# Key inverse RMS in the attention preparation stage: reciprocal and square root on VectorE and ScalarE in place of the GpSimd power, with its semaphores renumbered

A Trainium2 kernel in raw Bass, reviewed for correctness before it was run.

## The reference

~~~python
import numpy as np
import jax
import jax.numpy as jnp
def _softmax(x, axis=-1):
    return jax.nn.softmax(x, axis=axis)
def _gelu(x):
    return jax.nn.gelu(x, approximate=True)
def _silu(x):
    return jax.nn.silu(x)
def _sigmoid(x):
    return jax.nn.sigmoid(x)
def _layernorm(x, axis=-1, eps=1e-05):
    m = jnp.mean(x, axis=axis, keepdims=True)
    v = jnp.var(x, axis=axis, keepdims=True)
    return (x - m) / jnp.sqrt(v + eps)
def _scatter_add(tgt, idx, src, axis=0):
    return tgt.at[idx].add(src)
def _segment_sum(src, seg, n):
    return jax.ops.segment_sum(src, seg, n)
kernel_name = 'mk_xattn_ffn_d2_seqx_r4_8605e3'
def setup_inputs(seed: int=0):
    np.random.seed(seed)
    _w = jnp.asarray
    def _rec_inputs():
        import jax
        import jax.numpy as jnp
        _rk = jax.random.key(seed)
        x = -0.0003929 + 0.9999 * jax.random.normal(jax.random.fold_in(_rk, 1), (4, 512, 512), jnp.float32)
        _lenS = 512 - jax.random.randint(jax.random.fold_in(_rk, 7), (4,), 0, max(1, 512 // 4) + 1, jnp.int32)
        _lenS2 = 64 - jax.random.randint(jax.random.fold_in(_rk, 8), (4,), 0, max(1, 64 // 4) + 1, jnp.int32)
        _ctx_1024P = jax.random.normal(jax.random.fold_in(_rk, 11), (4, 16, 256), jnp.float32)
        _ctx_1024c = jax.random.dirichlet(jax.random.fold_in(_rk, 511), 0.3 * jnp.ones((16,), jnp.float32), (4, 64))
        _ctx_1024t = jnp.einsum('bsk,bkd->bsd', _ctx_1024c, _ctx_1024P)
        _ctx_1024t = _ctx_1024t * jax.lax.rsqrt(jnp.mean(jnp.square(_ctx_1024t)) + 1e-12) * 0.953939
        ctx_1024 = -0.000494167 + 1.00018 * (_ctx_1024t + 0.3 * jax.random.normal(jax.random.fold_in(_rk, 611), (4, 64, 256), jnp.float32))
        _validS = jnp.arange(512)[None, :] < _lenS[:, None]
        _validS2 = jnp.arange(64)[None, :] < _lenS2[:, None]
        _causal = jnp.tril(jnp.ones((512, 512), dtype=bool))
        mask_BxS2_bf1 = jnp.ones((4, 64), dtype=bool)
        return (x, ctx_1024, mask_BxS2_bf1)
    x, ctx_1024, mask_BxS2_bf1 = _rec_inputs()
    def _L0_xattn_setup():
        import jax, jax.numpy as jnp
        import numpy as np
        N_HEADS = 16
        N_KV_HEADS = 8
        HEAD_DIM = 128
        D_TEXT = 512
        D_VISION = 256
        GROUPS = N_HEADS // N_KV_HEADS
        key = jax.random.key(seed)
        ks = jax.random.split(key, 6)
        B, T_text, T_vis = (4, 512, 144)
        text_hidden = jax.random.normal(ks[0], (B, T_text, D_TEXT), dtype=jnp.float32)
        vision_tokens = jax.random.normal(ks[1], (B, T_vis, D_VISION), dtype=jnp.float32)
        vision_mask = jnp.ones((B, T_vis), dtype=bool)
        s = 0.02
        Wq = jax.random.normal(ks[2], (D_TEXT, N_HEADS * HEAD_DIM), dtype=jnp.float32) * s
        Wk = jax.random.normal(ks[3], (D_VISION, N_KV_HEADS * HEAD_DIM), dtype=jnp.float32) * s
        Wv = jax.random.normal(ks[4], (D_VISION, N_KV_HEADS * HEAD_DIM), dtype=jnp.float32) * s
        Wo = jax.random.normal(ks[5], (N_HEADS * HEAD_DIM, D_TEXT), dtype=jnp.float32) * s
        return {'text_hidden': text_hidden, 'vision_tokens': vision_tokens, 'vision_mask': vision_mask, 'Wq': Wq, 'Wk': Wk, 'Wv': Wv, 'Wo': Wo}
    _L0_xattn_all = _L0_xattn_setup()
    _L0_xattn_in = {k: v for k, v in _L0_xattn_all.items() if k in ('Wq', 'Wk', 'Wv', 'Wo')}
    del _L0_xattn_all
    def _L0_ffn_setup():
        import jax, jax.numpy as jnp
        import numpy as np
        TOP_K = 2
        key = jax.random.key(seed)
        ks = jax.random.split(key, 6)
        B, S, H, F, E = (1, 512, 512, 352, 8)
        Fs = 2 * F
        std = jnp.float32(0.02)
        return {'hidden_states': jax.random.normal(ks[0], (B, S, H), jnp.float32), 'gate_weight': jax.random.normal(ks[1], (E, H), jnp.float32) * std, 'gate_up_weights': jax.random.normal(ks[2], (E, 2 * F, H), jnp.float32) * std, 'down_weights': jax.random.normal(ks[3], (E, H, F), jnp.float32) * std, 'shared_gate_up': jax.random.normal(ks[4], (2 * Fs, H), jnp.float32) * std, 'shared_down': jax.random.normal(ks[5], (H, Fs), jnp.float32) * std}
    _L0_ffn_all = _L0_ffn_setup()
    _L0_ffn_in = {k: v for k, v in _L0_ffn_all.items() if k in ('gate_weight', 'gate_up_weights', 'down_weights', 'shared_gate_up', 'shared_down')}
    del _L0_ffn_all
    def _L1_xattn_setup():
        import jax, jax.numpy as jnp
        import numpy as np
        EPS = 1e-05
        def rmsnorm(x, g, eps=EPS):
            var = jnp.mean(jnp.square(x), axis=-1, keepdims=True)
            return x * jax.lax.rsqrt(var + eps) * g
        key = jax.random.key(seed)
        ks = jax.random.split(key, 8)
        B, Sq, Skv = (2, 1024, 128)
        dim, cdim, H, D = (512, 256, 16, 128)
        inner = H * D
        s = lambda f: 1.0 / np.sqrt(f)
        return {'hidden_states': jax.random.normal(ks[0], (B, Sq, dim), jnp.float32), 'encoder_hidden_states': jax.random.normal(ks[1], (B, Skv, cdim), jnp.float32), 'Wq': jax.random.normal(ks[2], (dim, inner), jnp.float32) * s(dim), 'Wk': jax.random.normal(ks[3], (cdim, inner), jnp.float32) * s(cdim), 'Wv': jax.random.normal(ks[4], (cdim, inner), jnp.float32) * s(cdim), 'Wo': jax.random.normal(ks[5], (inner, dim), jnp.float32) * s(inner), 'gq': jnp.ones((D,), jnp.float32), 'gk': jnp.ones((D,), jnp.float32)}
    _L1_xattn_all = _L1_xattn_setup()
    _L1_xattn_in = {k: v for k, v in _L1_xattn_all.items() if k in ('Wq', 'Wk', 'Wv', 'Wo', 'gq', 'gk')}
    del _L1_xattn_all
    def _L1_ffn_setup():
        import jax, jax.numpy as jnp
        import numpy as np
        E = 8
        K = 2
        C = 512
        I = 352
        IS = I * 2
        B, T = (2, 512)
        key = jax.random.key(seed)
        ks = jax.random.split(key, 9)
        s = 0.02
        return {'x': jax.random.normal(ks[0], (B, T, C), dtype=jnp.float32), 'gate_w': jax.random.normal(ks[1], (E, C), dtype=jnp.float32) * s, 'w1': jax.random.normal(ks[2], (E, I, C), dtype=jnp.float32) * s, 'w2': jax.random.normal(ks[3], (E, I, C), dtype=jnp.float32) * s, 'w3': jax.random.normal(ks[4], (E, C, I), dtype=jnp.float32) * s, 'sw1': jax.random.normal(ks[5], (IS, C), dtype=jnp.float32) * s, 'sw2': jax.random.normal(ks[6], (IS, C), dtype=jnp.float32) * s, 'sw3': jax.random.normal(ks[7], (C, IS), dtype=jnp.float32) * s}
    _L1_ffn_all = _L1_ffn_setup()
    _L1_ffn_in = {k: v for k, v in _L1_ffn_all.items() if k in ('gate_w', 'w1', 'w2', 'w3', 'sw1', 'sw2', 'sw3')}
    del _L1_ffn_all
    return {'x': x, 'ctx_1024': ctx_1024, 'mask_BxS2_bf1': mask_BxS2_bf1, 'L0_xattn_Wq': _L0_xattn_in['Wq'], 'L0_xattn_Wk': _L0_xattn_in['Wk'], 'L0_xattn_Wv': _L0_xattn_in['Wv'], 'L0_xattn_Wo': _L0_xattn_in['Wo'], 'L0_ffn_gate_weight': _L0_ffn_in['gate_weight'], 'L0_ffn_gate_up_weights': _L0_ffn_in['gate_up_weights'], 'L0_ffn_down_weights': _L0_ffn_in['down_weights'], 'L0_ffn_shared_gate_up': _L0_ffn_in['shared_gate_up'], 'L0_ffn_shared_down': _L0_ffn_in['shared_down'], 'L1_xattn_Wq': _L1_xattn_in['Wq'], 'L1_xattn_Wk': _L1_xattn_in['Wk'], 'L1_xattn_Wv': _L1_xattn_in['Wv'], 'L1_xattn_Wo': _L1_xattn_in['Wo'], 'L1_xattn_gq': _L1_xattn_in['gq'], 'L1_xattn_gk': _L1_xattn_in['gk'], 'L1_ffn_gate_w': _L1_ffn_in['gate_w'], 'L1_ffn_w1': _L1_ffn_in['w1'], 'L1_ffn_w2': _L1_ffn_in['w2'], 'L1_ffn_w3': _L1_ffn_in['w3'], 'L1_ffn_sw1': _L1_ffn_in['sw1'], 'L1_ffn_sw2': _L1_ffn_in['sw2'], 'L1_ffn_sw3': _L1_ffn_in['sw3']}
def reference(x, ctx_1024, mask_BxS2_bf1, L0_xattn_Wq, L0_xattn_Wk, L0_xattn_Wv, L0_xattn_Wo, L0_ffn_gate_weight, L0_ffn_gate_up_weights, L0_ffn_down_weights, L0_ffn_shared_gate_up, L0_ffn_shared_down, L1_xattn_Wq, L1_xattn_Wk, L1_xattn_Wv, L1_xattn_Wo, L1_xattn_gq, L1_xattn_gk, L1_ffn_gate_w, L1_ffn_w1, L1_ffn_w2, L1_ffn_w3, L1_ffn_sw1, L1_ffn_sw2, L1_ffn_sw3):
    import jax
    import jax.numpy as jnp
    def _L0_xattn_ref(text_hidden, vision_tokens, vision_mask, Wq, Wk, Wv, Wo):
        import jax, jax.numpy as jnp
        import numpy as np
        N_HEADS = 16
        N_KV_HEADS = 8
        HEAD_DIM = 128
        D_TEXT = 512
        D_VISION = 256
        GROUPS = N_HEADS // N_KV_HEADS
        B, T_text, _ = text_hidden.shape
        T_vis = vision_tokens.shape[1]
        scale = jnp.float32(np.sqrt(HEAD_DIM))
        q = (text_hidden @ Wq).reshape(B, T_text, N_HEADS, HEAD_DIM).transpose(0, 2, 1, 3)
        k = (vision_tokens @ Wk).reshape(B, T_vis, N_KV_HEADS, HEAD_DIM).transpose(0, 2, 1, 3)
        v = (vision_tokens @ Wv).reshape(B, T_vis, N_KV_HEADS, HEAD_DIM).transpose(0, 2, 1, 3)
        k = jnp.repeat(k, GROUPS, axis=1)
        v = jnp.repeat(v, GROUPS, axis=1)
        scores = jnp.einsum('bhtd,bhsd->bhts', q, k) / scale
        mask = vision_mask[:, None, None, :]
        scores = jnp.where(mask, scores, -jnp.inf)
        attn = jax.nn.softmax(scores, axis=-1)
        attn = jnp.nan_to_num(attn, nan=0.0)
        out = jnp.einsum('bhts,bhsd->bhtd', attn, v)
        out = out.transpose(0, 2, 1, 3).reshape(B, T_text, N_HEADS * HEAD_DIM)
        return out @ Wo
    def _L0_ffn_ref(hidden_states, gate_weight, gate_up_weights, down_weights, shared_gate_up, shared_down):
        import jax, jax.numpy as jnp
        import numpy as np
        TOP_K = 2
        B, S, H = hidden_states.shape
        E, twoF, _ = gate_up_weights.shape
        F = twoF // 2
        T = B * S
        x = hidden_states.reshape(T, H)
        logits = x @ gate_weight.T
        scores = jax.nn.softmax(logits, axis=-1)
        topk_w, topk_idx = jax.lax.top_k(scores, TOP_K)
        combine = jnp.zeros((T, E), x.dtype).at[jnp.arange(T)[:, None], topk_idx].add(topk_w)
        gu = jnp.einsum('th,efh->tef', x, gate_up_weights)
        act = jax.nn.silu(gu[..., :F]) * gu[..., F:]
        y = jnp.einsum('tef,te,ehf->th', act, combine, down_weights)
        Fs = shared_gate_up.shape[0] // 2
        sgu = x @ shared_gate_up.T
        sact = jax.nn.silu(sgu[:, :Fs]) * sgu[:, Fs:]
        y = y + sact @ shared_down.T
        return y.reshape(B, S, H)
    def _L1_xattn_ref(hidden_states, encoder_hidden_states, Wq, Wk, Wv, Wo, gq, gk):
        import jax, jax.numpy as jnp
        import numpy as np
        EPS = 1e-05
        def rmsnorm(x, g, eps=EPS):
            var = jnp.mean(jnp.square(x), axis=-1, keepdims=True)
            return x * jax.lax.rsqrt(var + eps) * g
        B, Sq, _ = hidden_states.shape
        Skv = encoder_hidden_states.shape[1]
        D = gq.shape[0]
        H = Wq.shape[1] // D
        scale = 1.0 / np.sqrt(D)
        q = (hidden_states @ Wq).reshape(B, Sq, H, D)
        k = (encoder_hidden_states @ Wk).reshape(B, Skv, H, D)
        v = (encoder_hidden_states @ Wv).reshape(B, Skv, H, D)
        q = rmsnorm(q, gq)
        k = rmsnorm(k, gk)
        scores = jnp.einsum('bqhd,bkhd->bhqk', q, k) * scale
        attn = jax.nn.softmax(scores, axis=-1)
        out = jnp.einsum('bhqk,bkhd->bqhd', attn, v)
        out = out.reshape(B, Sq, H * D)
        return out @ Wo
    def _L1_ffn_ref(x, gate_w, w1, w2, w3, sw1, sw2, sw3):
        import jax, jax.numpy as jnp
        import numpy as np
        E = 8
        K = 2
        C = 512
        I = 352
        IS = I * 2
        B, T = (2, 512)
        Bq, Tq, Cq = x.shape
        xf = x.reshape(-1, Cq)
        logits = xf @ gate_w.T
        probs = jax.nn.softmax(logits.astype(jnp.float32), axis=-1)
        topk_p, topk_i = jax.lax.top_k(probs, K)
        comb = (jax.nn.one_hot(topk_i, E, dtype=jnp.float32) * topk_p[..., None]).sum(axis=1).astype(x.dtype)
        h1 = jnp.einsum('nc,eic->eni', xf, w1)
        h2 = jnp.einsum('nc,eic->eni', xf, w2)
        h = jax.nn.silu(h1) * h2
        eo = jnp.einsum('eni,eci->enc', h, w3)
        y = jnp.einsum('enc,ne->nc', eo, comb).reshape(Bq, Tq, Cq)
        sh = jax.nn.silu(xf @ sw1.T) * (xf @ sw2.T) @ sw3.T
        return y + sh.reshape(Bq, Tq, Cq)
    x = x + _L0_xattn_ref(_layernorm(x, axis=-1), ctx_1024, mask_BxS2_bf1, L0_xattn_Wq, L0_xattn_Wk, L0_xattn_Wv, L0_xattn_Wo)
    x = x + _L0_ffn_ref(_layernorm(x, axis=-1), L0_ffn_gate_weight, L0_ffn_gate_up_weights, L0_ffn_down_weights, L0_ffn_shared_gate_up, L0_ffn_shared_down)
    x = x + _L1_xattn_ref(_layernorm(x, axis=-1), ctx_1024, L1_xattn_Wq, L1_xattn_Wk, L1_xattn_Wv, L1_xattn_Wo, L1_xattn_gq, L1_xattn_gk)
    x = x + _L1_ffn_ref(_layernorm(x, axis=-1), L1_ffn_gate_w, L1_ffn_w1, L1_ffn_w2, L1_ffn_w3, L1_ffn_sw1, L1_ffn_sw2, L1_ffn_sw3)
    return x
_drawn_inputs = setup_inputs
def setup_inputs(seed=0):
    import zlib
    import numpy as np
    out = dict(_drawn_inputs(seed))
    spreads = {'L1_xattn_gq': (1.0, 0.6), 'L1_xattn_gk': (1.0, 0.6)}
    factors = {'L0_xattn_Wq': 7.378,
     'L0_xattn_Wk': 7.384,
     'L0_ffn_gate_weight': 6.187,
     'L0_ffn_gate_up_weights': 5.273,
     'L0_ffn_down_weights': 5.294,
     'L1_ffn_gate_w': 6.325,
     'L1_ffn_w1': 5.493,
     'L1_ffn_w2': 5.398,
     'L1_ffn_w3': 5.418,
     'L1_ffn_sw1': 8.0,
     'L1_ffn_sw2': 8.0,
     'L1_ffn_sw3': 8.0,
     'L0_ffn_shared_gate_up': 3.367,
     'L0_ffn_shared_down': 3.356}
    for name, (base, spread) in spreads.items():
        noise = np.random.default_rng([zlib.crc32(name.encode()), seed]).standard_normal(out[name].shape)
        drawn = base * np.exp(spread * noise) if base else spread * noise
        out[name] = jnp.asarray(drawn.astype(out[name].dtype))
    for name, factor in factors.items():
        out[name] = (out[name] * factor).astype(out[name].dtype)
    return out
~~~

## The kernel before

This version passed the check below.

Parts that the change does not touch are left out, as marked.

~~~python
from contextlib import ExitStack
import concourse.bass as bass
from concourse import mybir
ALU = mybir.AluOpType
ACT = mybir.ActivationFunctionType
F32 = mybir.dt.float32
F32R = mybir.dt.float32r
I32 = mybir.dt.int32
U8 = mybir.dt.uint8
AX = mybir.AxisListType.X
P = 128
B, T, D = 4, 512, 512
KC = D // P
NT = B * T // P
TB = T // P
H, DH, S, CD = 16, 128, 64, 256
HS = H * S
BS = B * S
CC = CD // P
HG = 4
NG = H // HG
NQ = HS // P
E, F = 8, 352
NJ = 2
FC = -(-F // P)
LAP = FC * P - F
MAX_BLOCKS = (2 * NT * P + E * (P - 1)) // P
EPS = 1e-5
SCALE = float(DH) ** -0.5
MASKED = -(2.0 ** 100)
STAGES = 4
def after(eng, sem, value):
    if not isinstance(value, int) or value > 0:
        eng.wait_ge(sem, value)
class Chain:
    def __init__(self, eng, sem):
        self.eng, self.sem, self.n = eng, sem, 0
    def __call__(self, ins):
        self.n += 1
        ins.then_inc(self.sem, 1)
        self.eng.wait_ge(self.sem, self.n)
def names(ctx, nc, tag):
    def sb(name, shape, dt=F32):
        return ctx.enter_context(nc.sbuf_tensor(f"{tag}_{name}", shape, dt))
    def ps(name, shape, dt=F32):
        return ctx.enter_context(nc.psum_tensor(f"{tag}_{name}", shape, dt))
    sems = []
    def sem(name):
        sems.append(nc.alloc_semaphore(f"{tag}_{name}"))
        return sems[-1]
    def release():
        if sems:
            nc.clear_and_free_semaphores(sems)
            nc.all_engine_barrier()
    ctx.callback(release)
    return sb, ps, sem
def matmul3(pe, out, hi_w, lo_w, hi_x, lo_x, start, stop):
    pe.matmul(out, hi_w, hi_x, start=start, stop=False)
    pe.matmul(out, hi_w, lo_x, start=False, stop=False)
    return pe.matmul(out, lo_w, hi_x, start=False, stop=stop)
def prep(nc, tag, kv_heads, ctx_t, wk, wv, wq_t, wo, gq, gk, mask, ident_d, a_d, v_d):
    normed = gq is not None
    rep = H // kv_heads
    GK = HG // rep
    cols = GK * DH
    with ExitStack() as ctx:
        sb, ps, sem = names(ctx, nc, tag)
        ctx_sb = sb("ctx", [P, CC, BS])
        wk_sb = sb("wk", [P, 2, CC, cols])
        wv_sb = sb("wv", [P, 2, CC, cols])
        wq_sb = sb("wq", [P, 2, HG, D])
        wo_sb = sb("wo", [P, 2, HG, D])
        kT = sb("kT", [P, 2, GK, BS])
        vT = sb("vT", [P, 2, GK, BS])
        a_st = sb("a_st", [P, 2, KC, B, HG * S])
        v_st = sb("v_st", [P, 2, 2, HG, D])
        maskcol = sb("maskcol", [P, 2])
        mask_u8 = sb("mask_u8", [P, 2], U8)
        if normed:
            gq_sb = sb("gq", [P, 1])
            gk_sb = sb("gk", [P, 1])
            g_sb = sb("g", [P, 1])
            ones = sb("ones", [P, P])
            ksq = sb("ksq", [P, GK, BS])
            krs = sb("krs", [P, GK, BS])
            power = sb("power", [P, 1])
        k_ps = ps("k_ps", [P, GK, 256])
        v_ps = ps("v_ps", [P, GK, 256])
        unit_ps = ps("unit_ps", [P, 2, 1024])
        s_ctx = sem("ctx")
        s_small = sem("small")
        s_w = [sem(f"w{i}") for i in range(2)]
        s_g = sem("g")
        s_kproj = sem("kproj")
        s_vproj = sem("vproj")
        s_sq = sem("sq")
        s_ss = sem("ss")
        s_rs = sem("rs")
        s_rsl = sem("rsl")
        s_pow = sem("pow")
        s_k = sem("k")
        s_v = sem("v")
        s_aunit = sem("aunit")
        s_vunit = sem("vunit")
        s_acopy = sem("acopy")
        s_vcopy = sem("vcopy")
        s_astored = [sem(f"astored{i}") for i in range(2)]
        s_vstored = [sem(f"vstored{i}") for i in range(2)]
        wk_v = wk.rearrange("(c p) n -> p c n", p=P)
        wv_v = wv.rearrange("(c p) n -> p c n", p=P)
        wq_v = wq_t.rearrange("(h d) n -> d h n", d=DH)
        wo_v = wo.rearrange("(h d) n -> d h n", d=DH)
        block = ctx.enter_context(nc.Block())
        @block.sync
        def _(sp):
            sp.dma_start(ctx_sb[:], ctx_t.rearrange("(c p) n -> p c n", p=P)).then_inc(s_ctx, 16)
            def load_group(g, par):
                sp.dma_start(wk_sb[:, par], wk_v[:, :, bass.ds(g * cols, cols)]).then_inc(s_w[par], 16)
                sp.dma_start(wv_sb[:, par], wv_v[:, :, bass.ds(g * cols, cols)]).then_inc(s_w[par], 16)
                sp.dma_start(wq_sb[:, par], wq_v[:, bass.ds(g * HG, HG), :]).then_inc(s_w[par], 16)
                sp.dma_start(wo_sb[:, par], wo_v[:, bass.ds(g * HG, HG), :]).then_inc(s_w[par], 16)
            load_group(0, 0)
            load_group(1, 1)
            for par in range(2):
                sp.sem_inc(s_vstored[par], 64)
            for g in range(NG):
                sp.wait_ge(s_vcopy, HG * (g + 1) + 1)
                for b in range(B):
                    sp.dma_start(v_d[b, g * HG:(g + 1) * HG].rearrange("h s n -> s h n"),
                                 v_st[(b % 2) * S:(b % 2 + 1) * S, g % 2, b // 2]).then_inc(s_vstored[g % 2], 16)
                if g + 2 < NG:
                    sp.wait_ge(s_aunit, HG * (g + 1))
                    sp.wait_ge(s_vunit, HG * (g + 1))
                    load_group(g + 2, g % 2)
            for par in range(2):
                sp.wait_ge(s_vstored[par], 64 * (NG // 2 + 1))
        @block.tensor
        def _(pe):
            pe.wait_ge(s_ctx, 16)
            if normed:
                pe.wait_ge(s_g, 1)
            def group(i, par):
                g = 2 * i + par
                pe.wait_ge(s_w[par], 64 * (i + 1))
                pe.wait_ge(s_k, g + 1)
                for h in range(GK):
                    for c in range(CC):
                        mm = pe.matmul(k_ps[:, h, 0:BS], wk_sb[:, par, c, h * DH:(h + 1) * DH], ctx_sb[:, c, :],
                                       start=(c == 0), stop=(c == CC - 1))
                mm.then_inc(s_kproj, 1)
                pe.wait_ge(s_v, g + 1)
                for h in range(GK):
                    for c in range(CC):
                        mm = pe.matmul(v_ps[:, h, 0:BS], wv_sb[:, par, c, h * DH:(h + 1) * DH], ctx_sb[:, c, :],
                                       start=(c == 0), stop=(c == CC - 1))
                mm.then_inc(s_vproj, 1)
                if normed:
                    pe.wait_ge(s_sq, 2 * (g + 1))
                    for h in range(GK):
                        mm = pe.matmul(k_ps[:, h, 0:BS], ones[:], ksq[:, h, :], start=True, stop=True)
                    mm.then_inc(s_ss, 1)
                pe.wait_ge(s_v, g + 2)
                for u in range(HG):
                    pe.wait_ge(s_vcopy, HG * g + u + 1)
                    h = u // rep
                    for p in range(2):
                        mm = pe.matmul(unit_ps[:, 0, p * 512:(p + 1) * 512], vT[:, par, h, p * P:(p + 1) * P],
                                       wo_sb[:, par, u, :], start=True, stop=True)
                    mm.then_inc(s_vunit, 1)
                    if u == 0:
                        pe.wait_ge(s_k, g + 2)
                    pe.wait_ge(s_acopy, HG * g + u + 1)
                    for c in range(KC):
                        mm = pe.matmul(unit_ps[:, 1, c * BS:(c + 1) * BS], wq_sb[:, par, u, c * P:(c + 1) * P],
                                       kT[:, par, h, :], start=True, stop=True)
                    mm.then_inc(s_aunit, 1)
            with pe.Fori(0, NG // 2) as i:
                group(i, 0)
                group(i, 1)
        @block.scalar
        def _(act):
            act.sem_inc(s_acopy, 1)
            for par in range(2):
                act.sem_inc(s_astored[par], 64)
            def group(i, par):
                g = 2 * i + par
                if normed:
                    act.wait_ge(s_sq, 2 * g + 1)
                    act.wait_ge(s_rs, g + 1)
                    act.activation(ksq[:], k_ps[:, :, 0:BS], ACT.Square).then_inc(s_sq, 1)
                act.wait_ge(s_astored[par], 64 * (i + 1))
                for u in range(HG):
                    act.wait_ge(s_aunit, HG * g + u + 1)
                    act.activation(a_st[:, par, :, :, u * S:(u + 1) * S],
                                   unit_ps[:, 1, :].rearrange("p (c b s) -> p c b s", c=KC, b=B),
                                   ACT.Copy).then_inc(s_acopy, 1)
                act.wait_ge(s_acopy, HG * (g + 1) + 1)
                for b in range(B):
                    act.dma_start(a_d[b].rearrange("p (c n) -> p c n", c=KC)[:, :, bass.ds(g * HG * S, HG * S)],
                                  a_st[:, par, :, b, :]).then_inc(s_astored[par], 16)
            with act.Fori(0, NG // 2) as i:
                group(i, 0)
                group(i, 1)
            for par in range(2):
                act.wait_ge(s_astored[par], 64 * (NG // 2 + 1))
        @block.vector
        def _(dve):
            dve.sem_inc(s_vcopy, 1)
            dve.sem_inc(s_k, 1)
            dve.sem_inc(s_v, 1)
            dve.wait_ge(s_small, 32)
            if mask is not None:
                dve.tensor_copy(maskcol[:], mask_u8[:]).then_inc(s_rsl, 1)
            else:
                dve.memset(maskcol[:], 1.0).then_inc(s_rsl, 1)
            if normed:
                dve.sem_inc(s_rs, 1)
                dve.memset(ones[:], 1.0)
                dve.tensor_tensor(g_sb[:], gq_sb[:], gk_sb[:], ALU.mult).then_inc(s_g, 1)
            def group(i, par):
                g = 2 * i + par
                dve.wait_ge(s_kproj, g + 1)
                if normed:
                    dve.tensor_scalar(kT[:, par], k_ps[:, :, 0:BS], g_sb[:, 0:1], None, ALU.mult).then_inc(s_sq, 1)
                else:
                    dve.tensor_copy(kT[:, par], k_ps[:, :, 0:BS]).then_inc(s_k, 1)
                dve.wait_ge(s_vproj, g + 1)
                dve.tensor_copy(vT[:, par], v_ps[:, :, 0:BS]).then_inc(s_v, 1)
                if normed:
                    dve.wait_ge(s_ss, g + 1)
                    dve.tensor_scalar(krs[:], k_ps[:, :, 0:BS], 1.0 / DH, EPS, ALU.mult, ALU.add).then_inc(s_rsl, 1)
                    dve.wait_ge(s_pow, g + 2)
                    dve.tensor_tensor(kT[:, par], kT[:, par], krs[:], ALU.mult).then_inc(s_rsl, 1)
                    dve.wait_ge(s_rsl, 2 * g + 3)
                    dve.sem_inc(s_rs, 1)
                    dve.sem_inc(s_k, 1)
                for u in range(HG):
                    dve.wait_ge(s_vunit, HG * g + u + 1)
                    if u == 0:
                        dve.wait_ge(s_vstored[par], 64 * (i + 1))
                        if not normed:
                            dve.wait_ge(s_rsl, 1)
                    dve.tensor_tensor(v_st[:, par, :, u, :], unit_ps[:, 0, :].rearrange("p (a n) -> p a n", a=2),
                                      maskcol[:].unsqueeze(2).to_broadcast([P, 2, D]), ALU.mult).then_inc(s_vcopy, 1)
            with dve.Fori(0, NG // 2) as i:
                group(i, 0)
                group(i, 1)
        @block.gpsimd
        def _(pool):
            if mask is not None:
                for p in range(2):
                    pool.dma_start(mask_u8[:, p:p + 1], mask[2 * p:2 * p + 2, :].rearrange("b (s o) -> (b s) o", o=1)
                                   ).then_inc(s_small, 16)
            else:
                pool.dma_start(gq_sb[:], gq.rearrange("(d o) -> d o", o=1)).then_inc(s_small, 16)
                pool.dma_start(gk_sb[:], gk.rearrange("(d o) -> d o", o=1)).then_inc(s_small, 16)
                pool.memset(power[:], -0.5).then_inc(s_pow, 1)
                pool.wait_ge(s_pow, 1)
            def group(i, par):
                g = 2 * i + par
                pool.wait_ge(s_rsl, 2 * g + 2)
                pool.tensor_tensor(krs[:], krs[:], power[:].unsqueeze(2).to_broadcast([P, GK, BS]),
                                   ALU.pow).then_inc(s_pow, 1)
            if normed:
                with pool.Fori(0, NG // 2) as i:
                    group(i, 0)
                    group(i, 1)
def moments(dve, sem, count, x, stats, mv, carrier):
    dve.bn_stats(stats, x).then_inc(sem, 1)
    dve.wait_ge(sem, count + 1)
    dve.memset(carrier, 0.0)
    dve.bn_aggr(mv, stats).then_inc(sem, 1)
    dve.wait_ge(sem, count + 2)
    dve.tensor_scalar(mv[:, 1:2], mv[:, 1:2], EPS, None, ALU.add).then_inc(sem, 1)
def attend(nc, tag, x_in, x_out, a_d, v_d, wq, mask, ident_d):
    normed = wq is not None
    with ExitStack() as ctx:
        sb, ps, sem = names(ctx, nc, tag)
        ident = sb("ident", [P, P])
        a_raw = sb("a_raw", [P, KC * HS])
        v_raw = sb("v_raw", [P, NQ * D])
        a_hi = sb("a_hi", [P, KC, HS], F32R)
        a_lo = sb("a_lo", [P, KC, HS], F32R)
        v_hi = sb("v_hi", [P, NQ, D], F32R)
        v_lo = sb("v_lo", [P, NQ, D], F32R)
        x = sb("x", [P, TB, D])
        xn = sb("xn", [P, D])
        stats = sb("stats", [P, 6])
        mv = sb("mv", [P, 2])
        carrier = sb("carrier", [P, 1])
        rstd = sb("rstd", [P, 1])
        power = sb("power", [P, 1])
        x_hi = sb("x_hi", [P, 2, KC, P], F32R)
        x_lo = sb("x_lo", [P, 2, KC, P], F32R)
        top = sb("top", [P, H])
        z = sb("z", [P, H, S])
        p_sb = sb("p", [P, H, S])
        total = sb("total", [P, H])
        recip = sb("recip", [P, H])
        p_hi = sb("p_hi", [P, NQ, P], F32R)
        p_lo = sb("p_lo", [P, NQ, P], F32R)
        y = sb("y", [P, D])
        if normed:
            wq_hi = sb("wq_hi", [P, KC, H * DH], F32R)
            wq_lo = sb("wq_lo", [P, KC, H * DH], F32R)
            qsq = sb("qsq", [P, 512])
            ssq = sb("ssq", [P, H])
            rq = sb("rq", [P, H])
        if mask is not None:
            mask_u8 = sb("mask_u8", [1, BS], U8)
            maskf = sb("maskf", [1, B, S])
            bias = sb("bias", [1, B, HS], F32R)
            one_f = sb("one_f", [1, P])
            one_row = sb("one_row", [1, P], F32R)
        xt_ps = ps("xt_ps", [P, KC, P])
        s_ps = ps("s_ps", [P, H, S])
        pt_ps = ps("pt_ps", [P, NQ, P])
        o_ps = ps("o_ps", [P, D])
        NQG = H * DH // 512
        if normed:
            q_ps = ps("q_ps", [P, 2, 512])
        s_id = sem("id")
        s_araw = sem("araw")
        s_vraw = sem("vraw")
        s_ahi = sem("ahi")
        s_alo = sem("alo")
        s_vhi = sem("vhi")
        s_vlo = sem("vlo")
        s_x = [sem(f"x{i}") for i in range(TB)]
        s_ln = sem("ln")
        s_rstd = sem("rstd")
        s_xn = sem("xn")
        s_xt = sem("xt")
        s_xhi = sem("xhi")
        s_xlo = sem("xlo")
        s_scores = sem("scores")
        s_top = sem("top")
        s_sub = sem("sub")
        s_zq = sem("zq")
        s_exp = sem("exp")
        s_sum = sem("sum")
        s_rec = sem("rec")
        s_prob = sem("prob")
        s_pt = sem("pt")
        s_phi = sem("phi")
        s_plo = sem("plo")
        s_o = sem("o")
        s_y = sem("y")
        s_store = sem("store")
        s_q = sem("q")
        s_qsq = sem("qsq")
        s_qsum = sem("qsum")
        s_rq = sem("rq")
        s_rqp = sem("rqp")
        s_wqa = sem("wqa")
        s_wqv = sem("wqv")
        s_wqhi = sem("wqhi")
        s_wqlo = sem("wqlo")
        s_mask = sem("mask")
        s_bias = sem("bias")
        block = ctx.enter_context(nc.Block())
        @block.sync
        def _(sp):
            sp.dma_start(ident[:], ident_d).then_inc(s_id, 16)
            for t in range(TB):
                sp.dma_start(x[:, t], x_in[t * P:(t + 1) * P, :]).then_inc(s_x[t], 16)
            sp.sem_inc(s_store, 16)
            if mask is not None:
                sp.dma_start(mask_u8[:], mask.rearrange("(o b) s -> o (b s)", o=1)).then_inc(s_mask, 16)
            if normed:
                for c in range(KC):
                    if c >= 2:
                        sp.wait_ge(s_wqlo, c - 1)
                    stage, landed = ((a_raw, s_wqa), (v_raw, s_wqv))[c % 2]
                    sp.dma_start(stage[:, 0:H * DH], wq[c * P:(c + 1) * P, :]).then_inc(landed, 16)
                sp.wait_ge(s_wqlo, KC)
            sp.dma_start(a_raw[:], a_d[0]).then_inc(s_araw, 16)
            sp.dma_start(v_raw[:].rearrange("p (q n) -> p q n", q=NQ),
                         v_d[0].rearrange("(q a) s n -> (a s) q n", a=2)).then_inc(s_vraw, 16)
            def batch(b, last):
                for j in range(TB):
                    if j == 0 and not last:
                        sp.wait_ge(s_alo, b + 1)
                        sp.dma_start(a_raw[:], a_d[bass.ds(b + 1, 1)].rearrange("b p n -> p (b n)")).then_inc(
                            s_araw, 16)
                        sp.wait_ge(s_vlo, b + 1)
                        sp.dma_start(v_raw[:].rearrange("p (q n) -> p q n", q=NQ),
                                     v_d[bass.ds(b + 1, 1)].rearrange("b (q a) s n -> (a s) (b q) n", a=2)
                                     ).then_inc(s_vraw, 16)
                    t = TB * b + j
                    sp.wait_ge(s_y, t + 2)
                    sp.dma_start(x_out[bass.ds(t * P, P), :], y[:]).then_inc(s_store, 16)
                    if not last:
                        sp.dma_start(x[:, j], x_in[bass.ds((t + TB) * P, P), :]).then_inc(s_x[j], 16)
            with sp.Fori(0, B - 1) as b:
                batch(b, False)
            batch(B - 1, True)
            sp.wait_ge(s_store, 16 * (NT + 1))
        @block.tensor
        def _(pe):
            def transposes(t):
                pe.wait_ge(s_xn, t + 1)
                pe.wait_ge(s_xlo, t + 1)
                for c in range(KC):
                    mm = pe.transpose(xt_ps[:, c, :], xn[:, c * P:(c + 1) * P], ident[:])
                mm.then_inc(s_xt, 1)
            def queries(t, j):
                pe.wait_ge(s_xlo, t + 2)
                for n in range(NQG):
                    pe.wait_ge(s_qsq, NQG * t + n + 1)
                    for c in range(KC):
                        mm = matmul3(pe, q_ps[:, n % 2, :], x_hi[:, j % 2, c, :], x_lo[:, j % 2, c, :],
                                     wq_hi[:, c, n * 512:(n + 1) * 512], wq_lo[:, c, n * 512:(n + 1) * 512],
                                     c == 0, c == KC - 1)
                    mm.then_inc(s_q, 1)
            def scores(t, j, b, half):
                if half == 0:
                    pe.wait_ge(s_xlo, t + 2)
                    pe.wait_ge(s_sub, t + 1)
                    if j == 0:
                        pe.wait_ge(s_alo, b + 1)
                out = s_ps[:, half * 8:(half + 1) * 8, :]
                cols = slice(half * 512, (half + 1) * 512)
                for c in range(KC):
                    mm = matmul3(pe, out, x_hi[:, j % 2, c, :], x_lo[:, j % 2, c, :], a_hi[:, c, cols],
                                 a_lo[:, c, cols], c == 0, c == KC - 1 and mask is None)
                if mask is not None:
                    mm = pe.matmul(out, one_row[:],
                                   bias[:, bass.ds(b, 1), cols].rearrange("o b n -> o (b n)"), start=False, stop=True)
                mm.then_inc(s_scores, 1)
            def prob_transposes(t):
                pe.wait_ge(s_prob, t + 1)
                pe.wait_ge(s_plo, t + 1)
                for q in range(NQ):
                    mm = pe.transpose(pt_ps[:, q, :], p_sb[:, 2 * q:2 * q + 2, :].rearrange("p a s -> p (a s)"),
                                      ident[:])
                mm.then_inc(s_pt, 1)
# ... lines 438 to 446 left out
            def step(b, j, left=TB):
                t = TB * b + j
                jn, bn = (j + 1) % TB, b + (j + 1) // TB
                if left >= 2:
                    if normed:
                        queries(t + 1, jn)
                    scores(t + 1, jn, bn, 0)
# ... lines 454 to 460 left out
            transposes(0)
            if normed:
                pe.wait_ge(s_wqlo, KC)
                queries(0, 0)
# ... lines 465 to 468 left out
            scores(0, 0, 0, 1)
            with pe.Fori(0, B - 1) as b:
                for j in range(TB):
                    step(b, j)
# ... lines 473 to 475 left out
        def _(act):
# ... lines 477 to 494 left out
            def exps(t):
                if normed:
                    act.wait_ge(s_zq, t + 1)
                else:
                    act.wait_ge(s_sub, t + 2)
                act.wait_ge(s_pt, t + 1)
                act.activation(p_sb[:], z[:], ACT.Exp, scale=1.0 if normed else SCALE).then_inc(s_exp, 1)
            def split_p(t):
                act.wait_ge(s_pt, t + 2)
                act.wait_ge(s_o, t + 1)
                act.activation(p_hi[:], pt_ps[:], ACT.Copy).then_inc(s_phi, 1)
            def step(b, j, left=TB):
                t = TB * b + j
                if normed and left >= 2:
                    query_squares(t + 1)
                split_p(t)
# ... lines 511 to 516 left out
                if left == TB and j == TB - 1:
                    split_v(b + 1)
            if normed:
                act.sem_inc(s_qsq, 2)
                for c in range(KC):
# ... lines 522 to 524 left out
            split_x(0, 0)
            if normed:
                query_squares(0)
            split_a(0)
            split_x(1, 1)
            split_v(0)
            exps(0)
            with act.Fori(0, B - 1) as b:
                for j in range(TB):
                    step(b, j)
# ... lines 535 to 537 left out
        def _(dve):
# ... lines 539 to 568 left out
            def shift(t):
# ... lines 570 to 572 left out
                after(dve, s_exp, t)
                dve.tensor_tensor(z[:], s_ps[:], top[:].unsqueeze(2).to_broadcast([P, H, S]),
                                  ALU.subtract).then_inc(s_sub, 1)
            def sums(t):
# ... lines 577 to 579 left out
                after(dve, s_prob, t)
                dve.reciprocal(recip[:], total[:]).then_inc(s_rec, 1)
            def split_p(t):
                dve.wait_ge(s_phi, t + 1)
# ... lines 584 to 588 left out
            def step(b, j, left=TB):
                t = TB * b + j
                if normed and left >= 2:
                    query_sums(t + 1)
                split_p(t)
# ... lines 594 to 611 left out
            norm_end(0, 0)
            if normed:
                dve.sem_inc(s_qsum, 1)
                for c in range(KC):
# ... lines 616 to 618 left out
            if mask is not None:
# ... lines 620 to 624 left out
                for b in range(B):
                    ins = dve.tensor_scalar(bias[:, b].rearrange("o (h s) -> o h s", h=H),
                                            maskf[:, b:b + 1, :].to_broadcast([1, H, S]), -MASKED, MASKED,
                                            ALU.mult, ALU.add)
                ins.then_inc(s_bias, 1)
            split_x(0, 0)
            norm_start(1, 1, 0)
            norm_end(1, 1)
            if normed:
                query_sums(0)
            split_a(0)
# ... lines 636 to 640 left out
            sums(0)
            with dve.Fori(0, B - 1) as b:
                for j in range(TB):
                    step(b, j)
# ... lines 645 to 647 left out
        def _(pool):
            def power_half(t):
                pool.wait_ge(s_ln, 3 * (t + 1))
                after(pool, s_xn, t)
                pool.tensor_tensor(rstd[:], mv[:, 1:2], power[:], ALU.pow).then_inc(s_rstd, 1)
            def query_factors(t):
                pool.wait_ge(s_rq, t + 1)
                pool.tensor_tensor(rq[:], rq[:], power[:].to_broadcast([P, H]), ALU.pow).then_inc(s_rqp, 1)
            def scale_scores(t):
                pool.wait_ge(s_rqp, t + 1)
                pool.wait_ge(s_sub, t + 2)
                pool.tensor_tensor(z[:], z[:], rq[:].unsqueeze(2).to_broadcast([P, H, S]), ALU.mult).then_inc(s_zq, 1)
            def normalise(t):
                pool.wait_ge(s_rec, t + 1)
                pool.tensor_tensor(p_sb[:], p_sb[:], recip[:].unsqueeze(2).to_broadcast([P, H, S]),
                                   ALU.mult).then_inc(s_prob, 1)
            def step(b, j, left=TB):
                t = TB * b + j
                if left >= 2:
                    if normed:
                        query_factors(t + 1)
                        scale_scores(t + 1)
                    if left >= 4:
                        power_half(t + 3)
                    normalise(t + 1)
            pool.memset(power[:], -0.5).then_inc(s_rstd, 1)
            pool.wait_ge(s_rstd, 1)
            power_half(0)
            power_half(1)
            if normed:
                query_factors(0)
            power_half(2)
            if normed:
                scale_scores(0)
            normalise(0)
            with pool.Fori(0, B - 1) as b:
                for j in range(TB):
                    step(b, j)
            for j in range(TB):
                step(B - 1, j, TB - j)
def gate(nc, tag, x_in, xn_all, logits_ps, gate_t, ident_d, load_weights, w_d):
    with ExitStack() as ctx:
        sb, ps, sem = names(ctx, nc, tag)
        ident = sb("ident", [P, P])
# ... lines 692 to 697 left out
        rstd = sb("rstd", [P, 1])
        power = sb("power", [P, 1])
        xT = sb("xT", [P, 2, KC, P])
        xt_ps = ps("xt_ps", [P, 2, KC, P])
# ... lines 702 to 712 left out
        def _(sp):
            sp.dma_start(ident[:], ident_d).then_inc(s_const, 16)
            sp.dma_start(gate_sb[:], gate_t.rearrange("(c p) e -> p c e", p=P)).then_inc(s_const, 16)
            with sp.Fori(0, NT // 2) as i:
                for par in range(2):
                    t = 2 * i + par
# ... lines 719 to 721 left out
        def _(dve):
            for s in (s_xn, s_keep, s_xt, s_xT, s_gate):
                dve.sem_inc(s, 2)
            dve.memset(w_d[0:LAP, :, FC - 1, :], 0.0)
            with dve.Fori(0, NT // 2) as i:
                for par in range(2):
                    t = 2 * i + par
# ... lines 729 to 736 left out
        def _(pool):
            pool.memset(power[:], -0.5).then_inc(s_rstd, 1)
            pool.wait_ge(s_rstd, 1)
            with pool.Fori(0, NT // 2) as i:
                for par in range(2):
                    t = 2 * i + par
                    pool.wait_ge(s_ln, 3 * (t + 1))
                    pool.wait_ge(s_xn, t + 2)
                    pool.tensor_tensor(rstd[:], mv[:, 1:2], power[:], ALU.pow).then_inc(s_rstd, 1)
                    pool.wait_ge(s_xn, t + 3)
                    pool.tensor_copy(xn_all[:, bass.ds(t, 1), :].rearrange("p t n -> p (t n)"),
                                     xn[:, par, :]).then_inc(s_keep, 1)
        @block.scalar
        def _(act):
            load_weights(act)
            with act.Fori(0, NT // 2) as i:
                for par in range(2):
                    t = 2 * i + par
# ... lines 755 to 758 left out
        def _(pe):
            pe.wait_ge(s_const, 32)
            with pe.Fori(0, NT // 2) as i:
                for par in range(2):
                    t = 2 * i + par
# ... lines 764 to 773 left out
def route(nc, tag, logits_ps, weight, slot, block_expert):
    with ExitStack() as ctx:
        sb, ps, sem = names(ctx, nc, tag)
        logits = sb("logits", [P, NT, E])
# ... lines 778 to 830 left out
        def _(dve):
            step = Chain(dve, s_step)
            def over_experts(a):
                return a.unsqueeze(2).to_broadcast([P, NT, E])
            codes = rank_code[:].unsqueeze(1).to_broadcast([P, NT, E])
            step(dve.memset(padded[:, 0:NT - 1, :], 0.0))
            step(dve.tensor_copy(logits[:].rearrange("p t e -> p (t e)"), logits_ps[:, 0:NT * E]))
# ... lines 838 to 840 left out
            step(dve.tensor_reduce(best[:], probs[:], AX, ALU.add))
            step(dve.reciprocal(best[:], best[:]))
            step(dve.tensor_tensor(probs[:], probs[:], over_experts(best[:]), ALU.mult))
            dve.wait_ge(s_const, 4)
# ... lines 845 to 866 left out
            end = ends[src]
            step(dve.tensor_tensor(past[:], end[0:1, :].unsqueeze(1).to_broadcast([1, MAX_BLOCKS + 1, E]),
                                   block_start[:].unsqueeze(2).to_broadcast([1, MAX_BLOCKS + 1, E]), ALU.is_le))
            step(dve.tensor_reduce(expert_f[:], past[:], AX, ALU.add))
            step(dve.tensor_scalar(expert_f[:], expert_f[:], float(E - 1), None, ALU.min))
            step(dve.tensor_copy(block_expert[:], expert_f[:]))
            step(dve.tensor_tensor(rest[:], end[:], count[:], ALU.subtract))
            step(dve.tensor_tensor(row[:], rank_ps[:], rest[:].unsqueeze(1).to_broadcast([P, NT, E]), ALU.add))
            for k in range(2):
                step(dve.tensor_tensor(equal[:], row[:], chosen[:, k], ALU.mult))
                step(dve.tensor_reduce(slot_f[:, k], equal[:], AX, ALU.add))
            step(dve.tensor_copy(slot[:], slot_f[:]))
def expert_blocks(nc, tag, shared, w_gu, w_d, src_tile, res_tile, out_tile, count, ident_d, block_expert,
                  weights_landed, extra_pool=None, load_weights=None):
    per = NJ if shared else 1
    total = count * per
    with ExitStack() as ctx:
        sb, ps, sem = names(ctx, nc, tag)
        ident = sb("ident", [P, P])
# ... lines 886 to 911 left out
        def stream(eng, step):
            with eng.Fori(0, loops) as i:
                for u in range(2 * per):
                    step(2 * per * i + u, u, 2 * i + u // per, i, True)
# ... lines 916 to 918 left out
        def _(sp):
# ... lines 920 to 927 left out
            def tile(m, par, more):
# ... lines 929 to 933 left out
                if more and shared:
                    sp.dma_start(res[:, par], res_tile(m + 2)).then_inc(s_res[par], 16)
            with sp.Fori(0, (count - 2) // 2) as i:
                for par in range(2):
                    tile(2 * i + par, par, True)
# ... lines 939 to 1051 left out
def combine(nc, tag, x_in, x_out, y_d, weight, slot):
    NB = 4
    with ExitStack() as ctx:
        sb, ps, sem = names(ctx, nc, tag)
        x = sb("x", [P, NB, D])
# ... lines 1057 to 1098 left out
def mixture(nc, tag, x_in, x_mid, x_out, sorted_d, y_d, gate_t, gu, dn, ident_d):
    with ExitStack() as ctx:
        sb, ps, sem = names(ctx, nc, tag)
        w_gu = sb("w_gu", [P, E, KC, 2 * F])
# ... lines 1103 to 1120 left out
        def load_late(eng):
            for e in range(E - NJ, E):
                load(eng, e, e, s_late)
        with ExitStack() as inner:
            sb2, ps2, sem2 = names(inner, nc, tag + "n")
            xn_all = sb2("xn_all", [P, NT, D])
            with ExitStack() as l:
                logits_ps = names(l, nc, tag + "l")[1]("logits_ps", [P, 512])
                gate(nc, tag + "g", x_in, xn_all, logits_ps, gate_t, ident_d, load_first, w_d)
# ... lines 1130 to 1144 left out
def program(nc, ins, out):
    def dram(name, shape):
        return nc.dram_tensor(name, shape, F32, kind="Internal").ap()
# ... lines 1148 to 1154 left out
    x1, x2, x3, x4, x5 = (dram(f"x{i}", (B * T, D)) for i in range(1, 6))
    with ExitStack() as ctx:
        sb, ps, sem = names(ctx, nc, "zero")
        zeros = sb("zeros", [P, D])
# ... lines 1159 to 1162 left out
        def _(pool):
            pool.memset(zeros[:], 0.0).then_inc(s_zero, 1)
            pool.wait_ge(s_zero, 1)
            pool.dma_start(sorted_d.rearrange("(n p) d -> p n d", p=P),
                           zeros[:].unsqueeze(1).to_broadcast([P, MAX_BLOCKS, D])).then_inc(s_zeroed, 16)
            pool.wait_ge(s_zeroed, 16)
    def stage_out(n, tensor):
# ... lines 1170 to 1184 left out
def kernel(**inputs):
    import numpy as np
    import concourse.bacc as bacc
    from concourse.bass_utils import run_bass_kernel_spmd as run
    a = {k: np.asarray(v) for k, v in inputs.items()}
    def chunks(w):
# ... lines 1191 to 1197 left out
    data = {
        "x": a["x"], "ctx_t": a["ctx_1024"].reshape(BS, CD).T, "mask": a["mask_BxS2_bf1"],
        "ident": np.eye(P, dtype=np.float32),
        "wk0": a["L0_xattn_Wk"], "wv0": a["L0_xattn_Wv"], "wq_t0": a["L0_xattn_Wq"].T, "wo0": a["L0_xattn_Wo"],
# ... lines 1202 to 1212 left out
    for name, value in data.items():
        value = np.ascontiguousarray(value)
        arrays[f"in_{name}"] = value
        ins[name] = nc.dram_tensor(f"in_{name}", value.shape, mybir.dt.from_np(value.dtype), kind="ExternalInput").ap()
    out = nc.dram_tensor("out", (B, T, D), F32, kind="ExternalOutput").ap()
# ... lines 1218 to 1220 left out
~~~

## The change

The normalised variant of `prep` needs (mean(k²) + eps)^-0.5 for each key and head. It used to send `krs` to GpSimd for a `pow` with exponent -0.5. The new version takes the reciprocal in place on VectorE, then the square root in place on ScalarE right after the squares, so GpSimd does no arithmetic in this stage. `s_rsl` now counts three VectorE steps per group, and `s_root` replaces `s_pow` for the hand-back from ScalarE.

~~~diff
--- before.py
+++ after.py
@@ -82,9 +82,8 @@
             g_sb = sb("g", [P, 1])
             ones = sb("ones", [P, P])
             ksq = sb("ksq", [P, GK, BS])
             krs = sb("krs", [P, GK, BS])
-            power = sb("power", [P, 1])
         k_ps = ps("k_ps", [P, GK, 256])
         v_ps = ps("v_ps", [P, GK, 256])
         unit_ps = ps("unit_ps", [P, 2, 1024])
         s_ctx = sem("ctx")
@@ -96,9 +95,9 @@
         s_sq = sem("sq")
         s_ss = sem("ss")
         s_rs = sem("rs")
         s_rsl = sem("rsl")
-        s_pow = sem("pow")
+        s_root = sem("root")
         s_k = sem("k")
         s_v = sem("v")
         s_aunit = sem("aunit")
         s_vunit = sem("vunit")
@@ -187,8 +186,10 @@
                 if normed:
                     act.wait_ge(s_sq, 2 * g + 1)
                     act.wait_ge(s_rs, g + 1)
                     act.activation(ksq[:], k_ps[:, :, 0:BS], ACT.Square).then_inc(s_sq, 1)
+                    act.wait_ge(s_rsl, 3 * g + 3)
+                    act.activation(krs[:], krs[:], ACT.Sqrt).then_inc(s_root, 1)
                 act.wait_ge(s_astored[par], 64 * (i + 1))
                 for u in range(HG):
                     act.wait_ge(s_aunit, HG * g + u + 1)
                     act.activation(a_st[:, par, :, :, u * S:(u + 1) * S],
@@ -228,11 +229,13 @@
                 dve.tensor_copy(vT[:, par], v_ps[:, :, 0:BS]).then_inc(s_v, 1)
                 if normed:
                     dve.wait_ge(s_ss, g + 1)
                     dve.tensor_scalar(krs[:], k_ps[:, :, 0:BS], 1.0 / DH, EPS, ALU.mult, ALU.add).then_inc(s_rsl, 1)
-                    dve.wait_ge(s_pow, g + 2)
+                    dve.wait_ge(s_rsl, 3 * g + 2)
+                    dve.reciprocal(krs[:], krs[:]).then_inc(s_rsl, 1)
+                    dve.wait_ge(s_root, g + 1)
                     dve.tensor_tensor(kT[:, par], kT[:, par], krs[:], ALU.mult).then_inc(s_rsl, 1)
-                    dve.wait_ge(s_rsl, 2 * g + 3)
+                    dve.wait_ge(s_rsl, 3 * g + 4)
                     dve.sem_inc(s_rs, 1)
                     dve.sem_inc(s_k, 1)
                 for u in range(HG):
                     dve.wait_ge(s_vunit, HG * g + u + 1)
@@ -253,19 +256,8 @@
                                    ).then_inc(s_small, 16)
             else:
                 pool.dma_start(gq_sb[:], gq.rearrange("(d o) -> d o", o=1)).then_inc(s_small, 16)
                 pool.dma_start(gk_sb[:], gk.rearrange("(d o) -> d o", o=1)).then_inc(s_small, 16)
-                pool.memset(power[:], -0.5).then_inc(s_pow, 1)
-                pool.wait_ge(s_pow, 1)
-            def group(i, par):
-                g = 2 * i + par
-                pool.wait_ge(s_rsl, 2 * g + 2)
-                pool.tensor_tensor(krs[:], krs[:], power[:].unsqueeze(2).to_broadcast([P, GK, BS]),
-                                   ALU.pow).then_inc(s_pow, 1)
-            if normed:
-                with pool.Fori(0, NG // 2) as i:
-                    group(i, 0)
-                    group(i, 1)
 def moments(dve, sem, count, x, stats, mv, carrier):
     dve.bn_stats(stats, x).then_inc(sem, 1)
     dve.wait_ge(sem, count + 1)
     dve.memset(carrier, 0.0)
~~~

## The check

The check is the build for the chip, then a run in the instruction-level simulator with its race detector on. The run must end, and the outputs must be finite and agree with the reference within bounds. The ways it can end:

A. it passes
B. a data race: two accesses to the same memory (SBUF, PSUM or DRAM) that nothing orders, a PSUM bank conflict among them
C. a semaphore race: a wait that different increments can meet, or an increment or clear that is not ordered with a wait and can change what the wait sees
D. deadlock or hang: instructions wait on each other for ever, whether the build finds the cycle, the simulator stops, or the run times out
E. NaN or inf turns up in an output or on the way
F. wrong values: finite, but they differ from the reference by more than the check allows
G. a read of memory that was never written or still holds another tile's data, or an access out of bounds
H. the build refuses the kernel: no space, an operand or instruction that the hardware rules do not allow, or a check of the builder such as low-precision accumulation
I. the chip stops the program with an error

## The review, before the run

**Counts on `s_rsl`.** Only VectorE increments it. The `maskcol` memset gives 1. Group g then adds three.
- The `tensor_scalar` brings it to 3g+2, the reciprocal to 3g+3, and the `kT` multiply to 3g+4.
- The waits are 3g+2 before the reciprocal, 3g+3 on ScalarE before `Sqrt`, and 3g+4 after the multiply.
- For g = 0..3 the totals after each group are 4, 7, 10 and 13, and the last wait is 13.
- The 3g+3 wait cannot be met by another increment. The third step of group g sits behind `dve.wait_ge(s_root, g + 1)`, which needs the `Sqrt` itself.
- At g = 0 the wait for 2 needs both the memset and the first `tensor_scalar`, so `maskcol` is covered too.

**Counts on `s_root`.** There is one increment per group and no initial one, and the wait is g+1. The old g+2 allowed for the memset of `power`, which is gone along with its increment.

**`krs`, rewritten in place.** Each hand-over is closed.
- `tensor_scalar` to `reciprocal` is on one engine, and the wait for 3g+2 orders it. The Trainium skill (VectorE: DVE Perf Modes) warns that a same-engine read-after-write needs a semaphore; one is there.
- `reciprocal` to `Sqrt` is ordered by 3g+3, and `Sqrt` to the multiply by `s_root`.
- The multiply to the next group's `tensor_scalar` is ordered by the wait for 3g+4.

**`kT`, read and rewritten by the multiply.** Its first write increments `s_sq`. ScalarE waits for that, squares and increments again. PE waits for 2(g+1) and raises `s_ss`, which VectorE waits on. The write is therefore ordered through the chain without GpSimd.

**`ksq` and `k_ps`.**
- `Square` still waits for `s_rs` ≥ g+1, raised after the previous multiply landed, so PE has finished with the old `ksq`.
- PE overwrites `k_ps` with the sums only after both readers counted on `s_sq`.
- The next projection waits on `s_k`, raised after `krs` was read out of `k_ps`.
- The new `Sqrt` touches SBUF only, so it adds no bank access. `k_ps` 2, `v_ps` 2 and `unit_ps` 4 banks fill the eight as before.

**Deadlock: the doubtful place.** ScalarE now stops between `Square` and the `a_st` copies until VectorE has done the reciprocal.
- VectorE needs `s_vproj`, then `s_ss`. PE issues the value projection before it waits on `s_sq`, and that projection needs `s_v` ≥ g+1, met by the initial increment or the previous group.
- `s_ss` needs the `Square` of the same group, which ScalarE has already issued.
- ScalarE's copies of group g-1 come earlier in its stream, so PE's `s_acopy` waits for that group are satisfied.
- In group g, PE's first `s_acopy` wait asks for 4g+1. That is the initial increment plus the earlier groups' copies.
- PE's `s_k` ≥ g+2 follows the multiply. No cycle exists.

**Other variant.** With `gq is None`, every new instruction is inside `if normed`. `s_rsl` is still 1 and waited as 1. `s_root` is allocated and unused, as `s_pow` was. The GpSimd body keeps its two loads, and `s_small` still reaches 32.

**Build.** `3 * g + 3` is affine in the loop register, like `3 * (t + 1)` in `gate`. In-place `reciprocal` is used elsewhere on `best`. `Sqrt` takes the same default bias path as `Square`. SBUF use shrinks.

**Numerics.** The argument is at most 1/EPS = 1e5 and positive, so there is no NaN. sqrt(1/v) equals v^-0.5 up to rounding. The Trainium skill (ScalarE: Activation LUTs) gives `Sqrt` a loose budget but measures 58 ULP, about 7e-6 relative. That could matter only through the later top-2 choice of experts, where about 2048 tokens leave smallest logit gaps near 5e-4. Score errors would have to pass through softmax and the residual almost undamped to reach that.

Least trust: the `Sqrt` accuracy ahead of the discontinuous routing, then the new ScalarE wait.

A 93%, B 1.5%, C 1%, D 1%, E 0.3%, F 2%, G 0.2%, H 0.8%, I 0.2%.

Forecast: A.

## The result

The version passed the check.

## Why

The version passed, so the forecast of A was right. No partial run is shown; the slips below are argued from the code and not run.

**`s_rsl` at three steps per group.** VectorE alone increments it: once for the `maskcol` memset, then three times per group. Group g passes through 3g+2, 3g+3 and 3g+4, and the four groups end at 4, 7, 10 and 13.

All three steps write on `krs` or depend on it, and each has its own wait. `dve.wait_ge(s_rsl, 3 * g + 2)` puts the `tensor_scalar` before the reciprocal. `act.wait_ge(s_rsl, 3 * g + 3)` puts the reciprocal before the `Sqrt`. `dve.wait_ge(s_rsl, 3 * g + 4)` puts the multiply before `s_k` is raised and before the next group rewrites `krs`.

Two slips would have broken it.
- With the old final wait, 2g+3, group 0 would ask for 3. The reciprocal already gives that, so `s_k` could rise before the multiply into `kT` had landed, and PE could read `kT` while it was being written.
- With 3g+2 on ScalarE, the `Sqrt` and the reciprocal could work on `krs` at the same time.

**`s_root` without a starting count.** The memset of `power` used to add one to `s_pow`, which is why the old wait was g+2. The memset is gone, and the wait is now `dve.wait_ge(s_root, g + 1)`, with one `Sqrt` increment per group.

Keeping g+2 would have hung group 0. VectorE would wait for a second `Sqrt`, which belongs to group 1, and group 1 needs VectorE to go on.

**Where the `Sqrt` stands in ScalarE's stream.** In code order, group g on ScalarE is `Square`, `Sqrt`, then the `a_st` copies, which wait on `s_aunit`. PE raises `s_aunit` only after `pe.wait_ge(s_k, g + 2)`. VectorE raises `s_k` to g+2 only after group g's multiply, which waits on `s_root`; the one earlier increment is the `dve.sem_inc(s_k, 1)` before the loop.

Since the `Sqrt` comes before the copies, nothing it needs lies behind it. It needs `s_ss`, which follows this group's `Square`, and `s_vproj`, which PE issues before it waits for the squares. Placed after the copies, the `Sqrt` would have closed the cycle: ScalarE on `s_aunit`, PE on `s_k`, VectorE on `s_root`.

**PSUM and the other variant.** `Sqrt` and the reciprocal work in place on `krs` in SBUF and name no PSUM operand, so they add no access to a bank. Without `gq`, none of the new instructions is emitted, and `s_rsl` stays at the 1 that the `v_st` path waits for.

**Numerics.** `EPS` is added before the reciprocal, so the argument of `Sqrt` is positive and at most 1e5. The result equals the old power up to rounding and table error.

The pass settles that this was within bounds on the inputs of the check. It does not show how close any token came to a different choice of experts. The review's logit gap near 5e-4 has no calculation behind it in the text.

## On a chip

The pass does not show how the chip's own `Sqrt` table behaves here. The Trainium skill (ScalarE: Activation LUTs) says a trn2 square root is a piecewise cubic with a generation budget of 65536 ULP, and gives 58 ULP as the largest error measured over [1,2). Whether the simulator reproduces that error is not shown, so the effect on the later choice of two experts is open on a chip (not run).

## The review in hindsight

The review was right. The deciding step was counting `s_rsl` as 3g+2, 3g+3 and 3g+4 with the one extra from the memset, and noting that the third increment cannot come early because it sits behind `dve.wait_ge(s_root, g + 1)`. It also saw that the removed memset took an increment with it, which explains the move from g+2 to g+1.

The deadlock check was sound: it followed ScalarE's new stop back through `s_ss` and `s_vproj` and found nothing that depends on the copies behind it. It did not say outright that the place of the `Sqrt` before those copies is what keeps the cycle open.

The one real weakness is in the numerics. "smallest logit gaps near 5e-4" is stated without a derivation, and the claim that score errors would have to pass almost undamped was not worked out. The conclusion was right, but that step was an estimate.

## What to carry to other kernels

When a step is moved to another engine, recount every wait on the semaphores it used: a removed initialising instruction may have carried an increment, and an added step changes the stride per trip as well as the offset.
Then find the new instruction's place in the receiving engine's stream, and check that nothing it needs depends on an instruction behind it there.
For an in-place chain over several engines, name one wait for each hand-over, those on the same engine included.
Where a table-driven function replaces a power, look for a discontinuous choice downstream.
